# A change to a kernel

A Trainium2 kernel in Tile for eight cores. Each change is traced through the code before it is run; then its result is given, and at the end why.

## The kernel

This version passes the check below.

~~~python
import concourse.bass as bass
import concourse.tile as tile
from concourse import mybir
AF = mybir.ActivationFunctionType
ALU = mybir.AluOpType
BF = mybir.dt.bfloat16
FH = mybir.dt.float16
F32 = mybir.dt.float32
PSUM = bass.MemoryType.PSUM
ALLC = ("core_a", "core_b", "hbm")
CHUNKS = [256, 256]
L = 512
NE = 4
def input_shard_spec():
    return {
        "L0_attn_x": (("core_b", "hbm"), None, None),
        "L0_attn_dt_proj_w": ("core_a", None),
        "L0_attn_dt_proj_b": ("core_a",),
        "L0_attn_A_log": ("core_a", None),
        "L0_attn_D": ("core_a",),
        "L0_ffn_w1": (ALLC, None, None),
        "L0_ffn_b1": (ALLC, None),
        "L0_ffn_w2": (ALLC, None, None),
        "L0_ffn_ln_g": (ALLC, None),
        "L0_ffn_ln_b": (ALLC, None),
    }
def col(ap):
    return ap.unsqueeze(1)
def kernel(tc, ins, outs):
    nc = tc.nc
    out = outs[0]
    I = {k.replace("L0_attn_", "").replace("L0_ffn_", ""): v for k, v in ins.items()}
    V, S, G, P, Y = nc.vector, nc.scalar, nc.gpsimd, nc.tensor, nc.sync
    offs = [sum(CHUNKS[:i]) for i in range(len(CHUNKS))]
    NCH = len(CHUNKS)
    with tc.tile_pool(name="w", bufs=1) as w, \
            tc.tile_pool(name="k", bufs=2) as kp, \
            tc.tile_pool(name="ps", bufs=1, space=PSUM) as pp, \
            tc.manual_schedule():
        def psA(shape, dt=F32):
            return pp.tile(shape, dt, name="pa", tag="a", bufs=3)
        def psM(shape, dt=F32):
            return pp.tile(shape, dt, name="pm", tag="m", bufs=3)
        def psB(shape, dt=F32):
            return pp.tile(shape, dt, name="pb", tag="b", bufs=1)
        def sb(shape, dt, name):
            return w.tile(shape, dt, name=name)
        idb = sb([128, 128], BF, "idb")
        V.memset(idb[:], 1.0)
        wrm = sb([128, 512], BF, "wrm")
        V.memset(wrm[:], 0.0)
        xt = sb([128, 4, 128], BF, "xt")
        xsrc = I["x"][0].rearrange("(t p) d -> p t d", p=128)
        win = sb([128, 4, 128], BF, "win")
        cw = sb([128, 2, 4], BF, "cw")
        cb = sb([128, 2], BF, "cb")
        gb = sb([128, 2], BF, "gb")
        Al = sb([128, 16], BF, "Al")
        tD = sb([128, 2], BF, "tD")
        dtw = sb([128, 8], BF, "dtw")
        xpH = sb([128, 2, 256], BF, "xpH")
        xpD = sb([8, 256], BF, "xpD")
        w1n = sb([128, 4, 128], BF, "w1n")
        w2n = sb([128, 512], BF, "w2n")
        s3 = sb([128, 6], BF, "s3")
        opn = sb([128, 256], BF, "opn")
        cn = sb([8, 128], BF, "cn")
        b2r = sb([1, 1024], BF, "b2r")
        Y.dma_start(xt[:, 0:2], xsrc[:, 0:2])
        S.dma_start(xt[:, 2:4], xsrc[:, 2:4])
        G.dma_start(cw[:], I["conv_w"].rearrange("(h p) k -> p h k", p=128))
        S.preload_act_table_set("natural_log_exp_and_others")
        Y.dma_start(win[:], I["in_proj_w"].rearrange("(t p) d -> p t d", p=128))
        S.dma_start(gb[:, 0:1], col(I["ln_gamma"][:]))
        S.dma_start(gb[:, 1:2], col(I["ln_beta"][:]))
        Y.dma_start(Al[:], I["A_log"][:, :])
        G.affine_select(idb[:], idb[:], pattern=[[-1, 128]], compare_op=ALU.is_equal, fill=0.0, base=0,
                        channel_multiplier=1)
        Y.dma_start(xpH[:, 0, :], I["x_proj_w"][8:24, :].unsqueeze(0).to_broadcast([8, 16, 256]))
        Y.dma_start(xpH[:, 1, :], I["x_proj_w"][24:40, :].unsqueeze(0).to_broadcast([8, 16, 256]))
        Y.dma_start(dtw[:], I["dt_proj_w"][:, :])
        Y.dma_start(xpD[:], I["x_proj_w"][0:8, :])
        Y.dma_start(cb[:], I["conv_b"].rearrange("(h p) -> p h", p=128))
        Y.dma_start(tD[:, 0:1], col(I["dt_proj_b"][:]))
        Y.dma_start(tD[:, 1:2], col(I["D"][:]))
        Y.dma_start(w1n[:], I["w1"][0].rearrange("(t p) d -> p t d", p=128))
        Y.dma_start(w2n[:], I["w2"][0])
        Y.dma_start(s3[:, 0:1], col(I["ln_g"][0]))
        Y.dma_start(s3[:, 1:2], col(I["ln_b"][0]))
        Y.dma_start(s3[:, 2:6], I["b1"][0].rearrange("(t p) -> p t", p=128))
        Y.dma_start(opn[:], I["out_proj_w"][:, :])
        Y.dma_start(cn[:], I["centroids"][:, :])
        Y.dma_start(b2r[:], I["b2"][:, :].rearrange("e d -> (e d)").unsqueeze(0))
        hv = V.partition_id() // 4
        hp = P.partition_id() // 4
        eps = sb([128, 2], F32, "eps")
        V.memset(eps[:, 0:1], 1e-5)
        V.memset(eps[:, 1:2], 1e-10)
        idh = sb([128, 128], FH, "idh")
        V.tensor_copy(idh[:], idb[:])
        Z = sb([128, 248], FH, "Z")
        V.memset(Z[:], 0.0)
        V.memset(Z[:, 120:128], 1.0)
        G.affine_select(Z[:, 120:128], Z[:, 120:128], pattern=[[-16, 8]], compare_op=ALU.is_ge, fill=0.0, base=0,
                        channel_multiplier=1)
        G.affine_select(Z[:, 120:128], Z[:, 120:128], pattern=[[16, 8]], compare_op=ALU.is_ge, fill=0.0, base=15,
                        channel_multiplier=-1)
        ones1 = sb([1, 128], BF, "ones1")
        V.memset(ones1[:], 1.0)
        hT = sb([128, L + 3], FH, "hT")
        V.memset(hT[:, 0:3], 0.0)
        yr = [sb([128, 8, c // 8], FH, f"yr{i}") for i, c in enumerate(CHUNKS)]
        fall = [sb([c // 2, 8, 128], BF, f"fall{i}") for i, c in enumerate(CHUNKS)]
        rr = [sb([128, 8, c // 8], FH, f"rr{i}") for i, c in enumerate(CHUNKS)]
        Wall = sb([128, 8, 1028], BF, "Wall")
        with tc.collective(replica_groups=[list(range(8))],
                           shared_outs=[Wall[:]] + [t[:] for t in rr] + [t[:] for t in yr] + [t[:] for t in fall],
                           sems=1 + 3 * NCH) as cc:
            def send(i, dst, src, **kw):
                n = cc.remote_dma_broadcast_einops(dst, src, remote_sem=cc.sems[i], **kw)
                cc.wait_inc(cc.sems[i], n, acquire=[dst])
            def warm(n):
                pw = psB([128, 512])
                for _ in range(n):
                    P.matmul(pw[:], lhsT=wrm[:, 0:128], rhs=wrm[:], start=True, stop=True)
            warm(8)
            dg = sb([128, 2, 4, 128], BF, "dg")
            Wk = sb([128, 2, 4, 128], FH, "Wk")
            for hh in range(2):
                G.tensor_tensor(dg[:, hh], idb[:].unsqueeze(1).to_broadcast([128, 4, 128]),
                                cw[:, hh].unsqueeze(2).to_broadcast([128, 4, 128]), ALU.mult)
            st = sb([128, 4, 6], F32, "st")
            mv = sb([128, 4, 2], F32, "mv")
            for t in range(4):
                V.bn_stats(st[:, t, :], xt[:, t, :])
                V.bn_aggr(mv[:, t, :], st[:, t, :])
            lv = sb([128, 2, 4], F32, "lv")
            rs = sb([128, 2, 4], F32, "rs")
            Ae = sb([128, 16], F32, "Ae")
            S.activation(Ae[:], Al[:], AF.Exp)
            S.activation(lv[:, 0, :], mv[:, :, 1], AF.Ln, bias=eps[:, 1:2], scale=1.0 + 1e-5)
            S.activation(lv[:, 1, :], mv[:, :, 1], AF.Ln, bias=eps[:, 0:1])
            S.activation(rs[:], lv[:], AF.Exp, scale=-0.5)
            S.preload_act_table_set("silu_and_others")
            gbf = sb([128, 2], F32, "gbf")
            V.tensor_copy(gbf[:], gb[:])
            Ab = sb([128, 16], BF, "Ab")
            V.tensor_scalar(Ab[:], Ae[:], -1.0, None, ALU.mult)
            wzn = sb([128, 128], BF, "wzn")
            V.tensor_copy(wzn[:], win[:, bass.ds(hv + 2, 1), :].rearrange("p a b -> p (a b)"))
            hk = sb([128, 4, 128], FH, "hk")
            for t in range(4):
                V.tensor_scalar(hk[:, t, :], xt[:, t, :], mv[:, t, 0:1], rs[:, 0, t:t + 1], ALU.subtract, ALU.mult)
            pk = []
            for hh in range(2):
                pk.append(psM([128, 512]))
                P.matmul(pk[hh][:], lhsT=win[:, hh, :], rhs=dg[:, hh].rearrange("p a b -> p (a b)"), start=True, stop=True)
            pz = psM([128, 128], BF)
            P.transpose(pz[:], wzn[:], idb[:])
            pT = psA([128, 512], FH)
            for t in range(4):
                P.transpose(pT[:, t * 128:(t + 1) * 128], hk[:, t, :], idh[:])
            wz = sb([128, 128], BF, "wz")
            S.activation(wz[:], pz[:], AF.Copy)
            S.activation(Wk[:, 0].rearrange("p a b -> p (a b)"), pk[0][:], AF.Copy)
            V.tensor_scalar(hT[:, 3:], pT[:], gbf[:, 0:1], gbf[:, 1:2], ALU.mult, ALU.add)
            V.tensor_copy(Wk[:, 1].rearrange("p a b -> p (a b)"), pk[1][:])
            warm(2)
            cbf = sb([128, 2], F32, "cbf")
            V.tensor_copy(cbf[:], cb[:])
            xc = sb([128, 2, L], FH, "xc")
            zs = sb([128, L], FH, "zs")
            pzz = psA([128, L])
            P.matmul(pzz[:], lhsT=wz[:], rhs=hT[:, 3:], start=True, stop=True)
            S.activation(zs[:], pzz[:], AF.Silu)
            for hh in range(2):
                px = psA([128, L])
                for k in range(4):
                    P.matmul(px[:], lhsT=Wk[:, hh, k, :], rhs=hT[:, k:k + L], start=(k == 0), stop=(k == 3))
                S.activation(xc[:, hh, :], px[:], AF.Silu, bias=cbf[:, hh:hh + 1])
            S.preload_act_table_set("softplus")
            selA = sb([128, 16, 8, 16], BF, "selA")
            selE = sb([128, NE, 8, 16], FH, "selE")
            if NE:
                G.tensor_copy(selE[:].rearrange("p g j s -> p (g j) s"),
                              idb[:, 0:8 * NE].unsqueeze(2).to_broadcast([128, 8 * NE, 16]))
            for q in range(4):
                G.tensor_tensor(selA[:, 4 * q:4 * q + 4].rearrange("p g j s -> p (g j) s"),
                                idb[:, 32 * q:32 * q + 32].unsqueeze(2).to_broadcast([128, 32, 16]),
                                Ab[:].unsqueeze(1).to_broadcast([128, 32, 16]), ALU.mult)
            tDf = sb([128, 2], F32, "tDf")
            V.tensor_copy(tDf[:], tD[:])
            dD = sb([128, 128], FH, "dD")
            V.tensor_scalar(dD[:], idh[:], tDf[:, 1:2], 1.0 / 64, ALU.mult, ALU.mult)
            pd = psM([8, 128], BF)
            P.transpose(pd[:], dtw[:], idb[:])
            dtwT = sb([8, 128], BF, "dtwT")
            V.tensor_copy(dtwT[:], pd[:])
            px4 = psM([128, 4, 128], BF)
            for k in range(2):
                for hh in range(2):
                    P.transpose(px4[:, k * 2 + hh, :], xpH[:, k, hh * 128:hh * 128 + 128], idb[:])
            xpT = sb([128, 4, 128], BF, "xpT")
            V.tensor_copy(xpT[:], px4[:])
            pw = psM([128, 2, 128])
            for hh in range(2):
                P.matmul(pw[:, hh, :], lhsT=xpD[:, hh * 128:hh * 128 + 128], rhs=dtwT[:], start=True, stop=True)
            Wdt = sb([128, 2, 128], FH, "Wdt")
            V.tensor_copy(Wdt[:], pw[:])
            rk = sb([128, 4, 128], FH, "rk")
            for t in range(4):
                V.tensor_scalar(rk[:, t, :], xt[:, t, :], mv[:, t, 0:1], rs[:, 1, t:t + 1], ALU.subtract, ALU.mult)
            V.tensor_tensor(rk[:], rk[:], xt[:], ALU.add)
            pdt = psM([128, L])
            pB = psA([128, L])
            pC = psA([128, L])
            for hh in range(2):
                P.matmul(pdt[:], lhsT=Wdt[:, hh, :], rhs=xc[:, hh, :], start=(hh == 0), stop=(hh == 1))
            for k, pbc in ((0, pB), (1, pC)):
                for hh in range(2):
                    P.matmul(pbc[:], lhsT=xpT[:, 2 * k + hh, :], rhs=xc[:, hh, :], start=(hh == 0), stop=(hh == 1))
            Bs = sb([128, L], FH, "Bs")
            Cs = sb([128, L], FH, "Cs")
            sp = sb([128, L], F32, "sp")
            dth = sb([128, 2, L], BF, "dth")
            du = sb([128, L], FH, "du")
            V.tensor_scalar(Bs[:], pB[:], 0.125, None, ALU.mult)
            V.tensor_copy(Cs[:], pC[:])
            for c in range(NCH):
                sl = slice(offs[c], offs[c] + CHUNKS[c])
                S.activation(sp[:, sl], pdt[:, sl], AF.Softplus, bias=tDf[:, 0:1])
                V.scalar_tensor_tensor(du[:, sl], sp[:, sl], 0.125,
                                       xc[:, bass.ds(hv, 1), sl].rearrange("p a b -> p (a b)"), ALU.mult, ALU.mult)
                V.tensor_copy(dth[:, 0, sl], sp[:, sl])
                V.tensor_tensor(dth[:, 1, sl], sp[:, sl], dth[:, 0, sl], ALU.subtract)
            S.preload_act_table_set("natural_log_exp_and_others")
            dub = sb([128, 16, L], FH, "dub")
            for c in range(NCH):
                c0, n = offs[c], CHUNKS[c]
                for g in range(NE if c == 0 else 0, 16):
                    Y.dma_start(dub[:, g, c0:c0 + n],
                                du[8 * g:8 * g + 8, c0:c0 + n].unsqueeze(1).to_broadcast([8, 16, n]))
            pr = psM([128, 512], FH)
            for t in range(4):
                P.transpose(pr[:, t * 128:(t + 1) * 128], rk[:, t, :], idh[:])
            rT = sb([128, 512], FH, "rT")
            def prep_r():
                S.activation(rT[:], pr[:], AF.Copy)
                for c in range(NCH):
                    c0, n = offs[c], CHUNKS[c]
                    send(1 + 2 * NCH + c, rr[c][:], rT[:, c0:c0 + n].rearrange("p (s f) -> p s f", s=8),
                         rearrange="R p S f -> S p R f")
            s3f = sb([128, 6], F32, "s3f")
            pay = sb([128, 1028], BF, "pay")
            w1T = sb([128, 512], BF, "w1T")
            def prep_w1():
                p1 = psM([128, 512], BF)
                for t in range(4):
                    P.transpose(p1[:, t * 128:(t + 1) * 128], w1n[:, t, :], idb[:])
                G.tensor_copy(s3f[:], s3[:])
                S.activation(w1T[:], p1[:], AF.Copy)
                S.activation(pay[:, 0:512], p1[:], AF.Copy, scale=s3f[:, 0:1])
            def prep_w2():
                p2 = psM([128, 512], BF)
                for t in range(4):
                    P.transpose(p2[:, t * 128:(t + 1) * 128], w2n[:, t * 128:(t + 1) * 128], idb[:])
                S.activation(pay[:, 512:1024], p2[:], AF.Copy)
                p3 = psM([128, 4])
                for t in range(4):
                    P.matmul(p3[:, t:t + 1], lhsT=w1T[:, t * 128:(t + 1) * 128], rhs=s3[:, 1:2], start=True, stop=True)
                V.tensor_tensor(pay[:, 1024:1028], p3[:], s3f[:, 2:6], ALU.add)
            def send_w():
                send(0, Wall[:], pay[:], repeat="R p f -> S p R f")
            cf = sb([8, 128], F32, "cf")
            cst = sb([8, 8], F32, "cst")
            ch = sb([8, 2, 128], FH, "ch")
            rid = sb([128, 144], FH, "rid")
            oT = sb([128, 2, 144], FH, "oT")
            def prep_c():
                V.bn_stats(cst[:, 0:6], cn[:])
                V.bn_aggr(cst[:, 6:8], cst[:, 0:6])
                V.tensor_scalar(cf[:], cn[:], cst[:, 6:7], None, ALU.subtract)
                V.tensor_copy(ch[:, 0, :], cf[:])
                V.tensor_tensor(ch[:, 1, :], cf[:], ch[:, 0, :], ALU.subtract)
                V.tensor_copy(rid[:, 0:128], idh[:])
            def prep_o():
                pcc = psM([128, 2, 8], FH)
                for k in range(2):
                    P.transpose(pcc[:, k, :], ch[:, k, :], idh[0:8, 0:8])
                S.activation(rid[:, 128:144], pcc[:].rearrange("p a b -> p (a b)"), AF.Copy)
                po = psM([128, 2, 128], BF)
                for hh in range(2):
                    P.transpose(po[:, hh, :], opn[:, hh * 128:(hh + 1) * 128], idb[:])
                S.activation(oT[:, :, 0:128], po[:], AF.Copy, scale=64.0)
            def prep_m():
                pm2 = psM([128, 2, 8])
                for hh in range(2):
                    for k in range(2):
                        P.matmul(pm2[:, hh, :], lhsT=opn[:, hh * 128:(hh + 1) * 128],
                                 rhs=rid[:, 128 + 8 * k:136 + 8 * k], start=(k == 0), stop=(k == 1))
                V.tensor_scalar(oT[:, :, 128:136], pm2[:], 64.0, None, ALU.mult)
                V.scalar_tensor_tensor(oT[:, :, 136:144], pm2[:], 64.0, oT[:, :, 128:136], ALU.mult, ALU.subtract)
            bT = sb([8, 4, 128], BF, "bT")
            def prep_b():
                pb = psM([8, 4, 128], BF)
                for t in range(4):
                    P.transpose(pb[:, t, :], Wall[:, :, 1024 + t], idb[:])
                S.activation(bT[:], pb[:], AF.Copy)
            hs, yz, yps, pas = {}, {}, {}, {}
            seq = []
            for c in range(NCH):
                per = 512 // CHUNKS[c]
                seq += [(c, g0, per) for g0 in range(0, 16, per)]
            def decay(i):
                c, g0, per = seq[i]
                n, c0 = CHUNKS[c], offs[c]
                pa = psA([128, per * n])
                for j in range(per):
                    for k in range(2):
                        P.matmul(pa[:, j * n:(j + 1) * n], lhsT=selA[:, g0 + j].rearrange("p j s -> p (j s)"),
                                 rhs=dth[:, k, c0:c0 + n], start=(k == 0), stop=(k == 1))
                S.activation(pa[:], pa[:], AF.Exp)
                pas[i] = pa
            bts = {}
            def inputs_b(i):
                c, g0, per = seq[i]
                n, c0 = CHUNKS[c], offs[c]
                b = kp.tile([128, per, n], F32, name="bb", tag="bb", bufs=4)
                if c == 0 and g0 < NE:
                    pe = psM([128, per * n])
                    for j in range(per):
                        P.matmul(pe[:, j * n:(j + 1) * n], lhsT=selE[:, g0 + j].rearrange("p j s -> p (j s)"),
                                 rhs=du[:, c0:c0 + n], start=True, stop=True)
                    V.tensor_tensor(b[:], pe[:].rearrange("p (a b) -> p a b", a=per),
                                    Bs[:, c0:c0 + n].unsqueeze(1).to_broadcast([128, per, n]), ALU.mult)
                else:
                    G.tensor_tensor(b[:], dub[:, g0:g0 + per, c0:c0 + n],
                                    Bs[:, c0:c0 + n].unsqueeze(1).to_broadcast([128, per, n]), ALU.mult)
                bts[i] = b
            ylast = []
            def scans(i):
                c, g0, per = seq[i]
                n, c0 = CHUNKS[c], offs[c]
                if g0 == 0:
                    hs[c] = kp.tile([128, 16, n], FH, name=f"hs{c}", tag="hs")
                for j in range(per):
                    g = g0 + j
                    init = 0.0 if c == 0 else hs[c - 1][:, g, CHUNKS[c - 1] - 1:CHUNKS[c - 1]]
                    V.tensor_tensor_scan(hs[c][:, g, :], pas[i][:, j * n:(j + 1) * n], bts[i][:, j, :], init,
                                         ALU.mult, ALU.add)
                hC = kp.tile([128, per, n], FH, name="hC", tag="hC", bufs=3)
                V.tensor_tensor(hC[:], hs[c][:, g0:g0 + per, :],
                                Cs[:, c0:c0 + n].unsqueeze(1).to_broadcast([128, per, n]), ALU.mult)
                ylast.append((i, hC))
            def ysum():
                i, hC = ylast.pop(0)
                c, g0, per = seq[i]
                n, c0 = CHUNKS[c], offs[c]
                if g0 == 0:
                    yps[c] = psM([128, n])
                    P.matmul(yps[c][:], lhsT=dD[:], rhs=xc[:, bass.ds(hp, 1), c0:c0 + n], start=True, stop=False)
                for j in range(per):
                    g = g0 + j
                    P.matmul(yps[c][:], lhsT=Z[:, 120 - 8 * g:248 - 8 * g], rhs=hC[:, j, :], start=False,
                             stop=(g == 15))
            def gate(c):
                n, c0 = CHUNKS[c], offs[c]
                yz[c] = kp.tile([128, n], FH, name="yz", tag="yz")
                V.tensor_tensor(yz[c][:], yps[c][:], zs[:, c0:c0 + n], ALU.mult)
            def exchange(c):
                send(1 + c, yr[c][:], yz[c][:].rearrange("p (s f) -> p s f", s=8), rearrange="R p S f -> S p R f")
            def post(c):
                n, c0 = CHUNKS[c], offs[c]
                T, F = n // 2, n // 8
                d = {}
                N = min(512, 8 * T)
                def t_(shape, dt, name):
                    d[name] = kp.tile(shape, dt, name=name, tag=name)
                    return d[name]
                def s_proj():
                    px1 = d["px1"] = psM([T, 136])
                    lts = [yr[c][:, 4 * hh:4 * hh + 4, :].rearrange("p b f -> p (b f)") for hh in range(2)]
                    lr = rr[c][:, 0:4, :].rearrange("p b f -> p (b f)")
                    P.matmul(px1[:], lhsT=lr, rhs=rid[:, 0:136], start=True, stop=False)
                    P.matmul(px1[:, 128:136], lhsT=lr, rhs=rid[:, 136:144], start=False, stop=False)
                    for hh in range(2):
                        P.matmul(px1[:], lhsT=lts[hh], rhs=oT[:, hh, 0:136], start=False, stop=False)
                        P.matmul(px1[:, 128:136], lhsT=lts[hh], rhs=oT[:, hh, 136:144], start=False, stop=(hh == 1))
                def s_stats():
                    px1 = d["px1"]
                    s = t_([T, 48], F32, "ss")
                    V.bn_stats(s[:, 0:6], px1[:, 0:128])
                    V.bn_aggr(s[:, 6:8], s[:, 0:6])
                    S.activation(s[:, 16:17], s[:, 7:8], AF.Ln, bias=eps[0:T, 1:2], scale=1.0 + 1e-5)
                    S.activation(s[:, 17:18], s[:, 7:8], AF.Ln, bias=eps[0:T, 0:1])
                    S.activation(s[:, 18:20], s[:, 16:18], AF.Exp, scale=-0.5)
                    V.max(s[:, 8:16], px1[:, 128:136])
                    oh = t_([T, 8], BF, "oh")
                    V.tensor_scalar(oh[:], px1[:, 128:136], s[:, 8:9], None, ALU.is_equal)
                    D = t_([T, 8, T], BF, "D")
                    V.tensor_tensor(D[:], idb[0:T, 0:T].unsqueeze(1).to_broadcast([T, 8, T]),
                                    oh[:].unsqueeze(2).to_broadcast([T, 8, T]), ALU.mult)
                def s_mask():
                    px1, s, oh, D = d["px1"], d["ss"], d["oh"], d["D"]
                    xh = t_([T, 128], BF, "xh")
                    V.tensor_scalar(xh[:], px1[:, 0:128], s[:, 6:7], s[:, 18:19], ALU.subtract, ALU.mult)
                    V.tensor_scalar(s[:, 20:21], s[:, 8:9], s[:, 19:20], -80.0, ALU.mult, ALU.max)
                    po_ = psM([8, T], BF)
                    P.transpose(po_[:], oh[:], idb[0:T, 0:T])
                    pxm = psB([128, 8 * T])
                    for k in range(8 * T // N):
                        P.matmul(pxm[:, k * N:(k + 1) * N], lhsT=xh[:],
                                 rhs=D[:].rearrange("p e t -> p (e t)")[:, k * N:(k + 1) * N], start=True, stop=True)
                    S.activation(s[:, 21:22], s[:, 20:21], AF.Exp, scale=-1.0)
                    xm = t_([128, 8 * T], BF, "xm")
                    for k in range(8 * T // N):
                        S.activation(xm[:, k * N:(k + 1) * N], pxm[:, k * N:(k + 1) * N], AF.Copy)
                    ohT = t_([8, T], BF, "ohT")
                    V.tensor_copy(ohT[:], po_[:])
                def s_l1():
                    s, oh, xm, ohT, px1 = d["ss"], d["oh"], d["xm"], d["ohT"], d["px1"]
                    ph = psM([128, 4, T])
                    for t in range(4):
                        P.matmul(ph[:, t, :], lhsT=bT[:, t, :], rhs=ohT[:], start=True, stop=False)
                        for e in range(8):
                            P.matmul(ph[:, t, :], lhsT=Wall[:, e, t * 128:(t + 1) * 128],
                                     rhs=xm[:, e * T:(e + 1) * T], start=False, stop=(e == 7))
                    hr = t_([128, 4, T], BF, "hr")
                    S.activation(hr[:], ph[:], AF.Relu)
                    V.tensor_scalar(s[:, 22:23], s[:, 21:22], 1.0, None, ALU.add)
                    V.reciprocal(s[:, 23:24], s[:, 22:23])
                    V.tensor_scalar(s[:, 24:32], oh[:], s[:, 23:24], None, ALU.mult)
                    base = t_([T, 128], F32, "base")
                    V.tensor_scalar(base[:], px1[:, 0:128], s[:, 6:7], s[:, 19:20], ALU.subtract, ALU.mult)
                    V.tensor_tensor(base[:], px1[:, 0:128], base[:], ALU.add)
                def s_l2():
                    po2 = d["po2"] = psB([T, 8, 128])
                    for k in range(2):
                        P.matmul(po2[:, 4 * k:4 * k + 4, :].rearrange("p a b -> p (a b)"), lhsT=ones1[:, 0:T],
                                 rhs=b2r[:, 512 * k:512 * k + 512], start=True, stop=False)
                        for t in range(4):
                            P.matmul(po2[:, 4 * k:4 * k + 4, :], lhsT=d["hr"][:, t, :],
                                     rhs=Wall[:, 4 * k:4 * k + 4, 512 + t * 128:640 + t * 128], start=False,
                                     stop=(t == 3))
                def s_sel():
                    sel = t_([T, 8, 128], BF, "sel")
                    pf = d["pf"] = psM([T, 128])
                    for k in range(2):
                        V.tensor_tensor(sel[:, 4 * k:4 * k + 4], d["po2"][:, 4 * k:4 * k + 4],
                                        d["ss"][:, 24 + 4 * k:28 + 4 * k].unsqueeze(2).to_broadcast([T, 4, 128]), ALU.mult)
                        for e in range(4 * k, 4 * k + 4):
                            P.matmul(pf[:], lhsT=idb[0:T, 0:T], rhs=sel[:, e, :], start=(e == 0), stop=(e == 7))
                def s_out():
                    fin = t_([T, 128], BF, "fin")
                    V.tensor_tensor(fin[:], d["pf"][:], d["base"][:], ALU.add)
                    send(1 + NCH + c, fall[c][:], fin[:], repeat="R p f -> S p R f")
                    for b in range(4):
                        (Y if b < 2 else S).dma_start(out[b, c0:c0 + n, :].rearrange("(r f) d -> f r d", r=8),
                                                      fall[c][b * F:(b + 1) * F])
                return [s_proj, s_stats, s_mask, s_l1, s_l2, s_sel, s_out]
            NS = len(seq)
            todo = {1: [prep_r, prep_c], 2: [prep_w1], 3: [prep_w2], 4: [send_w, prep_o], 5: [prep_m]}
            pending = []
            firstof = {c: min(i for i, q in enumerate(seq) if q[0] == c) for c in range(NCH)}
            for i in range(NE // seq[0][2]):
                inputs_b(i)
            for i in range(2):
                decay(i)
            for i in range(2):
                if i >= NE // seq[0][2]:
                    inputs_b(i)
            for i in range(NS):
                c, g0, per = seq[i]
                if i + 2 < NS:
                    decay(i + 2)
                    if not (i + 2 < NE // seq[0][2]):
                        inputs_b(i + 2)
                scans(i)
                if i and seq[i][0] == seq[i - 1][0] and len(ylast) > 1:
                    ysum()
                if i + 1 == NS or seq[i + 1][0] != c:
                    while ylast:
                        ysum()
                    gate(c)
                    exchange(c)
                    if c == 0:
                        pass
                    pending += post(c)
                    skip = 1
                    continue
                for f in todo.get(i, []):
                    f()
                if c == 1 and i == firstof[1]:
                    prep_b()
                if pending and i > firstof[c]:
                    pending.pop(0)()
            while pending:
                pending.pop(0)()
~~~

## The check

Each version is built for the chip and then run in the instruction-level simulator with its race detector on. The run must end, and the outputs must be finite and agree with the reference within bounds. A version can fail by a data race, a semaphore race, a deadlock, NaN or inf, wrong values, a read of memory that it has not written, or a refusal by the build. The simulator fills memory that was never written with NaN and refuses most reads of bytes that still belong to an earlier tile. Tile gives a tile its slot at its first write; tiles of one tag take their slots in the order in which the code first writes them, while other ready work may be reordered; a deadlock over slots is found when the kernel is built.

## Change 1, to the kernel above

~~~diff
--- before.py
+++ after.py
@@ -65,14 +65,14 @@
         s3 = sb([128, 6], BF, "s3")
         opn = sb([128, 256], BF, "opn")
         cn = sb([8, 128], BF, "cn")
-        b2r = sb([1, 1024], BF, "b2r")
+        b2r = sb([8, 128], BF, "b2r")
         Y.dma_start(xt[:, 0:2], xsrc[:, 0:2])
         S.dma_start(xt[:, 2:4], xsrc[:, 2:4])
-        G.dma_start(cw[:], I["conv_w"].rearrange("(h p) k -> p h k", p=128))
-        S.preload_act_table_set("natural_log_exp_and_others")
-        Y.dma_start(win[:], I["in_proj_w"].rearrange("(t p) d -> p t d", p=128))
+        Y.dma_start(cw[:], I["conv_w"].rearrange("(h p) k -> p h k", p=128))
+        S.dma_start(win[:], I["in_proj_w"].rearrange("(t p) d -> p t d", p=128))
         S.dma_start(gb[:, 0:1], col(I["ln_gamma"][:]))
         S.dma_start(gb[:, 1:2], col(I["ln_beta"][:]))
+        S.preload_act_table_set("natural_log_exp_and_others")
         Y.dma_start(Al[:], I["A_log"][:, :])
         G.affine_select(idb[:], idb[:], pattern=[[-1, 128]], compare_op=ALU.is_equal, fill=0.0, base=0,
                         channel_multiplier=1)
@@ -90,7 +90,7 @@
         Y.dma_start(s3[:, 2:6], I["b1"][0].rearrange("(t p) -> p t", p=128))
         Y.dma_start(opn[:], I["out_proj_w"][:, :])
         Y.dma_start(cn[:], I["centroids"][:, :])
-        Y.dma_start(b2r[:], I["b2"][:, :].rearrange("e d -> (e d)").unsqueeze(0))
+        Y.dma_start(b2r[:], I["b2"][:, :])
         hv = V.partition_id() // 4
         hp = P.partition_id() // 4
         eps = sb([128, 2], F32, "eps")
@@ -105,8 +105,6 @@
                         channel_multiplier=1)
         G.affine_select(Z[:, 120:128], Z[:, 120:128], pattern=[[16, 8]], compare_op=ALU.is_ge, fill=0.0, base=15,
                         channel_multiplier=-1)
-        ones1 = sb([1, 128], BF, "ones1")
-        V.memset(ones1[:], 1.0)
         hT = sb([128, L + 3], FH, "hT")
         V.memset(hT[:, 0:3], 0.0)
         yr = [sb([128, 8, c // 8], FH, f"yr{i}") for i, c in enumerate(CHUNKS)]
@@ -133,14 +131,16 @@
             mv = sb([128, 4, 2], F32, "mv")
             for t in range(4):
                 V.bn_stats(st[:, t, :], xt[:, t, :])
+            for t in range(4):
                 V.bn_aggr(mv[:, t, :], st[:, t, :])
             lv = sb([128, 2, 4], F32, "lv")
             rs = sb([128, 2, 4], F32, "rs")
             Ae = sb([128, 16], F32, "Ae")
             S.activation(Ae[:], Al[:], AF.Exp)
             S.activation(lv[:, 0, :], mv[:, :, 1], AF.Ln, bias=eps[:, 1:2], scale=1.0 + 1e-5)
+            S.activation(rs[:, 0, :], lv[:, 0, :], AF.Exp, scale=-0.5)
             S.activation(lv[:, 1, :], mv[:, :, 1], AF.Ln, bias=eps[:, 0:1])
-            S.activation(rs[:], lv[:], AF.Exp, scale=-0.5)
+            S.activation(rs[:, 1, :], lv[:, 1, :], AF.Exp, scale=-0.5)
             S.preload_act_table_set("silu_and_others")
             gbf = sb([128, 2], F32, "gbf")
             V.tensor_copy(gbf[:], gb[:])
@@ -161,11 +161,22 @@
             for t in range(4):
                 P.transpose(pT[:, t * 128:(t + 1) * 128], hk[:, t, :], idh[:])
             wz = sb([128, 128], BF, "wz")
+            S.activation(Wk[:, 0].rearrange("p a b -> p (a b)"), pk[0][:], AF.Copy)
             S.activation(wz[:], pz[:], AF.Copy)
-            S.activation(Wk[:, 0].rearrange("p a b -> p (a b)"), pk[0][:], AF.Copy)
-            V.tensor_scalar(hT[:, 3:], pT[:], gbf[:, 0:1], gbf[:, 1:2], ALU.mult, ALU.add)
+            V.tensor_scalar(hT[:, 3:3 + 256], pT[:, 0:256], gbf[:, 0:1], gbf[:, 1:2], ALU.mult, ALU.add)
+            S.activation(hT[:, 3 + 256:], pT[:, 256:512], AF.Identity, scale=gbf[:, 0:1], bias=gbf[:, 1:2])
             V.tensor_copy(Wk[:, 1].rearrange("p a b -> p (a b)"), pk[1][:])
-            warm(2)
+            pd = psM([8, 128], BF)
+            P.transpose(pd[:], dtw[:], idb[:])
+            dtwT = sb([8, 128], BF, "dtwT")
+            px4 = psM([128, 4, 128], BF)
+            for k in range(2):
+                for hh in range(2):
+                    P.transpose(px4[:, k * 2 + hh, :], xpH[:, k, hh * 128:hh * 128 + 128], idb[:])
+            xpT = sb([128, 4, 128], BF, "xpT")
+            Wdt = sb([128, 2, 128], FH, "Wdt")
+            V.tensor_copy(dtwT[:], pd[:])
+            V.tensor_copy(xpT[:], px4[:])
             cbf = sb([128, 2], F32, "cbf")
             V.tensor_copy(cbf[:], cb[:])
             xc = sb([128, 2, L], FH, "xc")
@@ -178,6 +189,11 @@
                 for k in range(4):
                     P.matmul(px[:], lhsT=Wk[:, hh, k, :], rhs=hT[:, k:k + L], start=(k == 0), stop=(k == 3))
                 S.activation(xc[:, hh, :], px[:], AF.Silu, bias=cbf[:, hh:hh + 1])
+                if hh == 0:
+                    pw = psM([128, 2, 128])
+                    for k in range(2):
+                        P.matmul(pw[:, k, :], lhsT=xpD[:, k * 128:k * 128 + 128], rhs=dtwT[:], start=True, stop=True)
+                    V.tensor_copy(Wdt[:], pw[:])
             S.preload_act_table_set("softplus")
             selA = sb([128, 16, 8, 16], BF, "selA")
             selE = sb([128, NE, 8, 16], FH, "selE")
@@ -192,54 +208,53 @@
             V.tensor_copy(tDf[:], tD[:])
             dD = sb([128, 128], FH, "dD")
             V.tensor_scalar(dD[:], idh[:], tDf[:, 1:2], 1.0 / 64, ALU.mult, ALU.mult)
-            pd = psM([8, 128], BF)
-            P.transpose(pd[:], dtw[:], idb[:])
-            dtwT = sb([8, 128], BF, "dtwT")
-            V.tensor_copy(dtwT[:], pd[:])
-            px4 = psM([128, 4, 128], BF)
-            for k in range(2):
-                for hh in range(2):
-                    P.transpose(px4[:, k * 2 + hh, :], xpH[:, k, hh * 128:hh * 128 + 128], idb[:])
-            xpT = sb([128, 4, 128], BF, "xpT")
-            V.tensor_copy(xpT[:], px4[:])
-            pw = psM([128, 2, 128])
-            for hh in range(2):
-                P.matmul(pw[:, hh, :], lhsT=xpD[:, hh * 128:hh * 128 + 128], rhs=dtwT[:], start=True, stop=True)
-            Wdt = sb([128, 2, 128], FH, "Wdt")
-            V.tensor_copy(Wdt[:], pw[:])
             rk = sb([128, 4, 128], FH, "rk")
             for t in range(4):
                 V.tensor_scalar(rk[:, t, :], xt[:, t, :], mv[:, t, 0:1], rs[:, 1, t:t + 1], ALU.subtract, ALU.mult)
             V.tensor_tensor(rk[:], rk[:], xt[:], ALU.add)
+            cf = sb([8, 128], F32, "cf")
+            cst = sb([8, 8], F32, "cst")
+            ch = sb([8, 2, 128], FH, "ch")
+            rid = sb([128, 144], FH, "rid")
+            oT = sb([128, 2, 144], FH, "oT")
+            V.bn_stats(cst[:, 0:6], cn[:])
+            V.bn_aggr(cst[:, 6:8], cst[:, 0:6])
+            V.tensor_scalar(cf[:], cn[:], cst[:, 6:7], None, ALU.subtract)
+            V.tensor_copy(ch[:, 0, :], cf[:])
+            V.tensor_tensor(ch[:, 1, :], cf[:], ch[:, 0, :], ALU.subtract)
+            V.tensor_copy(rid[:, 0:128], idh[:])
             pdt = psM([128, L])
-            pB = psA([128, L])
-            pC = psA([128, L])
+            pBC = psB([128, 2, L])
+            pB, pC = pBC[:, 0, :], pBC[:, 1, :]
             for hh in range(2):
                 P.matmul(pdt[:], lhsT=Wdt[:, hh, :], rhs=xc[:, hh, :], start=(hh == 0), stop=(hh == 1))
             for k, pbc in ((0, pB), (1, pC)):
                 for hh in range(2):
-                    P.matmul(pbc[:], lhsT=xpT[:, 2 * k + hh, :], rhs=xc[:, hh, :], start=(hh == 0), stop=(hh == 1))
+                    P.matmul(pbc, lhsT=xpT[:, 2 * k + hh, :], rhs=xc[:, hh, :], start=(hh == 0), stop=(hh == 1))
             Bs = sb([128, L], FH, "Bs")
             Cs = sb([128, L], FH, "Cs")
             sp = sb([128, L], F32, "sp")
             dth = sb([128, 2, L], BF, "dth")
             du = sb([128, L], FH, "du")
-            V.tensor_scalar(Bs[:], pB[:], 0.125, None, ALU.mult)
-            V.tensor_copy(Cs[:], pC[:])
             for c in range(NCH):
                 sl = slice(offs[c], offs[c] + CHUNKS[c])
                 S.activation(sp[:, sl], pdt[:, sl], AF.Softplus, bias=tDf[:, 0:1])
+            S.preload_act_table_set("natural_log_exp_and_others")
+            def after_dt(c):
+                sl = slice(offs[c], offs[c] + CHUNKS[c])
                 V.scalar_tensor_tensor(du[:, sl], sp[:, sl], 0.125,
                                        xc[:, bass.ds(hv, 1), sl].rearrange("p a b -> p (a b)"), ALU.mult, ALU.mult)
                 V.tensor_copy(dth[:, 0, sl], sp[:, sl])
                 V.tensor_tensor(dth[:, 1, sl], sp[:, sl], dth[:, 0, sl], ALU.subtract)
-            S.preload_act_table_set("natural_log_exp_and_others")
+                V.tensor_scalar(Bs[:, sl], pBC[:, 0, sl], 0.125, None, ALU.mult)
+            after_dt(0)
             dub = sb([128, 16, L], FH, "dub")
-            for c in range(NCH):
+            def spread(c):
                 c0, n = offs[c], CHUNKS[c]
                 for g in range(NE if c == 0 else 0, 16):
-                    Y.dma_start(dub[:, g, c0:c0 + n],
+                    (S if c == 0 and g in (NE + 1, NE + 3) else Y).dma_start(dub[:, g, c0:c0 + n],
                                 du[8 * g:8 * g + 8, c0:c0 + n].unsqueeze(1).to_broadcast([8, 16, n]))
+            spread(0)
             pr = psM([128, 512], FH)
             for t in range(4):
                 P.transpose(pr[:, t * 128:(t + 1) * 128], rk[:, t, :], idh[:])
@@ -271,18 +286,6 @@
                 V.tensor_tensor(pay[:, 1024:1028], p3[:], s3f[:, 2:6], ALU.add)
             def send_w():
                 send(0, Wall[:], pay[:], repeat="R p f -> S p R f")
-            cf = sb([8, 128], F32, "cf")
-            cst = sb([8, 8], F32, "cst")
-            ch = sb([8, 2, 128], FH, "ch")
-            rid = sb([128, 144], FH, "rid")
-            oT = sb([128, 2, 144], FH, "oT")
-            def prep_c():
-                V.bn_stats(cst[:, 0:6], cn[:])
-                V.bn_aggr(cst[:, 6:8], cst[:, 0:6])
-                V.tensor_scalar(cf[:], cn[:], cst[:, 6:7], None, ALU.subtract)
-                V.tensor_copy(ch[:, 0, :], cf[:])
-                V.tensor_tensor(ch[:, 1, :], cf[:], ch[:, 0, :], ALU.subtract)
-                V.tensor_copy(rid[:, 0:128], idh[:])
             def prep_o():
                 pcc = psM([128, 2, 8], FH)
                 for k in range(2):
@@ -359,6 +362,7 @@
                 if g0 == 0:
                     yps[c] = psM([128, n])
                     P.matmul(yps[c][:], lhsT=dD[:], rhs=xc[:, bass.ds(hp, 1), c0:c0 + n], start=True, stop=False)
+                P.matmul(yps[c][:], lhsT=wrm[:, 0:128], rhs=wrm[:, 0:n], start=False, stop=False)
                 for j in range(per):
                     g = g0 + j
                     P.matmul(yps[c][:], lhsT=Z[:, 120 - 8 * g:248 - 8 * g], rhs=hC[:, j, :], start=False,
@@ -374,6 +378,7 @@
                 T, F = n // 2, n // 8
                 d = {}
                 N = min(512, 8 * T)
+                last = c == NCH - 1
                 def t_(shape, dt, name):
                     d[name] = kp.tile(shape, dt, name=name, tag=name)
                     return d[name]
@@ -398,8 +403,15 @@
                     oh = t_([T, 8], BF, "oh")
                     V.tensor_scalar(oh[:], px1[:, 128:136], s[:, 8:9], None, ALU.is_equal)
                     D = t_([T, 8, T], BF, "D")
-                    V.tensor_tensor(D[:], idb[0:T, 0:T].unsqueeze(1).to_broadcast([T, 8, T]),
-                                    oh[:].unsqueeze(2).to_broadcast([T, 8, T]), ALU.mult)
+                    def mkD(eng, e0, e1):
+                        eng.tensor_tensor(D[:, e0:e1], idb[0:T, 0:T].unsqueeze(1).to_broadcast([T, e1 - e0, T]),
+                                          oh[:, e0:e1].unsqueeze(2).to_broadcast([T, e1 - e0, T]), ALU.mult)
+                    if last:
+                        mkD(G, 5, 8)
+                        mkD(V, 0, 5)
+                        warm(7)
+                    else:
+                        mkD(G, 0, 8)
                 def s_mask():
                     px1, s, oh, D = d["px1"], d["ss"], d["oh"], d["D"]
                     xh = t_([T, 128], BF, "xh")
@@ -407,6 +419,8 @@
                     V.tensor_scalar(s[:, 20:21], s[:, 8:9], s[:, 19:20], -80.0, ALU.mult, ALU.max)
                     po_ = psM([8, T], BF)
                     P.transpose(po_[:], oh[:], idb[0:T, 0:T])
+                    ohT = t_([8, T], BF, "ohT")
+                    V.tensor_copy(ohT[:], po_[:])
                     pxm = psB([128, 8 * T])
                     for k in range(8 * T // N):
                         P.matmul(pxm[:, k * N:(k + 1) * N], lhsT=xh[:],
@@ -414,61 +428,70 @@
                     S.activation(s[:, 21:22], s[:, 20:21], AF.Exp, scale=-1.0)
                     xm = t_([128, 8 * T], BF, "xm")
                     for k in range(8 * T // N):
-                        S.activation(xm[:, k * N:(k + 1) * N], pxm[:, k * N:(k + 1) * N], AF.Copy)
-                    ohT = t_([8, T], BF, "ohT")
-                    V.tensor_copy(ohT[:], po_[:])
+                        if last and k:
+                            V.tensor_copy(xm[:, k * N:(k + 1) * N], pxm[:, k * N:(k + 1) * N])
+                        else:
+                            S.activation(xm[:, k * N:(k + 1) * N], pxm[:, k * N:(k + 1) * N], AF.Copy)
                 def s_l1():
                     s, oh, xm, ohT, px1 = d["ss"], d["oh"], d["xm"], d["ohT"], d["px1"]
                     ph = psM([128, 4, T])
+                    hr = t_([128, 4, T], BF, "hr")
                     for t in range(4):
                         P.matmul(ph[:, t, :], lhsT=bT[:, t, :], rhs=ohT[:], start=True, stop=False)
                         for e in range(8):
                             P.matmul(ph[:, t, :], lhsT=Wall[:, e, t * 128:(t + 1) * 128],
                                      rhs=xm[:, e * T:(e + 1) * T], start=False, stop=(e == 7))
-                    hr = t_([128, 4, T], BF, "hr")
-                    S.activation(hr[:], ph[:], AF.Relu)
+                        if t % 2:
+                            S.activation(hr[:, t - 1:t + 1], ph[:, t - 1:t + 1], AF.Relu)
                     V.tensor_scalar(s[:, 22:23], s[:, 21:22], 1.0, None, ALU.add)
                     V.reciprocal(s[:, 23:24], s[:, 22:23])
-                    V.tensor_scalar(s[:, 24:32], oh[:], s[:, 23:24], None, ALU.mult)
+                    gt = t_([T, 8], BF, "gt")
+                    V.tensor_scalar(gt[:], oh[:], s[:, 23:24], None, ALU.mult)
+                    V.tensor_scalar(s[:, 24:25], s[:, 19:20], 1.0, None, ALU.add)
+                    V.scalar_tensor_tensor(s[:, 25:26], s[:, 6:7], -1.0, s[:, 19:20], ALU.mult, ALU.mult)
                     base = t_([T, 128], F32, "base")
-                    V.tensor_scalar(base[:], px1[:, 0:128], s[:, 6:7], s[:, 19:20], ALU.subtract, ALU.mult)
-                    V.tensor_tensor(base[:], px1[:, 0:128], base[:], ALU.add)
+                    S.activation(base[:], px1[:, 0:128], AF.Identity, scale=s[:, 24:25], bias=s[:, 25:26])
                 def s_l2():
+                    pg = psM([8, T], BF)
+                    P.transpose(pg[:], d["gt"][:], idb[0:T, 0:T])
+                    gtT = t_([8, T], BF, "gtT")
+                    V.tensor_copy(gtT[:], pg[:])
                     po2 = d["po2"] = psB([T, 8, 128])
                     for k in range(2):
-                        P.matmul(po2[:, 4 * k:4 * k + 4, :].rearrange("p a b -> p (a b)"), lhsT=ones1[:, 0:T],
-                                 rhs=b2r[:, 512 * k:512 * k + 512], start=True, stop=False)
                         for t in range(4):
                             P.matmul(po2[:, 4 * k:4 * k + 4, :], lhsT=d["hr"][:, t, :],
-                                     rhs=Wall[:, 4 * k:4 * k + 4, 512 + t * 128:640 + t * 128], start=False,
+                                     rhs=Wall[:, 4 * k:4 * k + 4, 512 + t * 128:640 + t * 128], start=(t == 0),
                                      stop=(t == 3))
                 def s_sel():
                     sel = t_([T, 8, 128], BF, "sel")
                     pf = d["pf"] = psM([T, 128])
+                    P.matmul(pf[:], lhsT=d["gtT"][:], rhs=b2r[:], start=True, stop=False)
                     for k in range(2):
                         V.tensor_tensor(sel[:, 4 * k:4 * k + 4], d["po2"][:, 4 * k:4 * k + 4],
-                                        d["ss"][:, 24 + 4 * k:28 + 4 * k].unsqueeze(2).to_broadcast([T, 4, 128]), ALU.mult)
+                                        d["gt"][:, 4 * k:4 * k + 4].unsqueeze(2).to_broadcast([T, 4, 128]), ALU.mult)
                         for e in range(4 * k, 4 * k + 4):
-                            P.matmul(pf[:], lhsT=idb[0:T, 0:T], rhs=sel[:, e, :], start=(e == 0), stop=(e == 7))
+                            P.matmul(pf[:], lhsT=idb[0:T, 0:T], rhs=sel[:, e, :], start=False, stop=(e == 7))
                 def s_out():
                     fin = t_([T, 128], BF, "fin")
                     V.tensor_tensor(fin[:], d["pf"][:], d["base"][:], ALU.add)
                     send(1 + NCH + c, fall[c][:], fin[:], repeat="R p f -> S p R f")
                     for b in range(4):
-                        (Y if b < 2 else S).dma_start(out[b, c0:c0 + n, :].rearrange("(r f) d -> f r d", r=8),
+                        (Y if b < 2 or not last else S).dma_start(out[b, c0:c0 + n, :].rearrange("(r f) d -> f r d", r=8),
                                                       fall[c][b * F:(b + 1) * F])
                 return [s_proj, s_stats, s_mask, s_l1, s_l2, s_sel, s_out]
             NS = len(seq)
-            todo = {1: [prep_r, prep_c], 2: [prep_w1], 3: [prep_w2], 4: [send_w, prep_o], 5: [prep_m]}
+            todo = {1: [prep_r], 2: [prep_w1], 3: [prep_w2], 4: [send_w, prep_o], 5: [prep_m]}
             pending = []
             firstof = {c: min(i for i, q in enumerate(seq) if q[0] == c) for c in range(NCH)}
-            for i in range(NE // seq[0][2]):
-                inputs_b(i)
             for i in range(2):
                 decay(i)
             for i in range(2):
-                if i >= NE // seq[0][2]:
-                    inputs_b(i)
+                inputs_b(i)
+            sl0 = slice(0, CHUNKS[0])
+            V.tensor_copy(Cs[:, sl0], pBC[:, 1, sl0])
+            after_dt(1)
+            spread(1)
+            V.tensor_copy(Cs[:, CHUNKS[0]:], pBC[:, 1, CHUNKS[0]:])
             for i in range(NS):
                 c, g0, per = seq[i]
                 if i + 2 < NS:
@@ -494,5 +517,6 @@
                     prep_b()
                 if pending and i > firstof[c]:
                     pending.pop(0)()
+            warm(7)
             while pending:
                 pending.pop(0)()
~~~

### Trace

1. Hunks in order.
 - `b2r` becomes [8,128]. `cw` moves to the sync queue, `win` to the scalar queue, and the table preload moves later. `ones1` is dropped.
 - The `bn_stats`/`bn_aggr` loops are split, and `rs` is computed in halves.
 - `hT` is written by V (columns 3..258) and S (259..514). `warm(2)` is removed. The `pd`, `px4` and `pw` preparation moves up (tag m).
 - The centroid preparation moves ahead of the loop. `pB`/`pC` become one `pBC` on tag b.
 - `after_dt` and `spread` split the per-chunk work, with two `dub` DMAs on S.
 - A zero matmul goes into `ysum`. `D` is built on G, or on G and V. `xm` is split over S and V. `ohT` moves earlier.
 - `gt`/`gtT` replace the gate columns, and the `b2` bias moves into `pf`. `base` moves to S. `warm(7)` appears twice.

2. PSUM space. Tag a holds 3 banks and tag m holds 3. Tag b has one slot; its largest tile, [128,1024] F32, is 4 KiB, or 2 banks. `pBC` [128,2,512] F32 is also 4 KiB. The total is 8 banks, as before. Each `pBC` half fills one bank, so no matmul crosses a bank.

3. Tag b order: `warm(8)`, `pBC`, `pxm`(0), `po2`(0), `warm(7)`, `warm(7)` in `s_stats`(1), `pxm`(1), `po2`(1). Does `pBC` release before `pxm`(0)? Its readers are the `Bs` lines in `after_dt(0)` and `after_dt(1)` and the two `Cs` copies, all ahead of the main loop. With `per`=2, chunk 0 is i=0..7 and chunk 1 is i=8..15. Pops come at i=9..14, six of them, ending with `s_sel`(0), which reads `po2`(0). The first `warm(7)` follows that, so its slot does come free. Warm tiles have no readers and end with their last matmul.

4. Tag m, start: `pk0`, `pk1`, `pz`, `pd`, `px4`, `pw`, `pdt`, `pr`, `pe0`, `pe1`.
 - `pd` needs a free slot, such as `pk0`'s once it is read by the `Wk[:, 0]` copy on S. That copy is now ahead of `wz` and needs only P's earlier matmul.
 - `px4` needs a free slot, such as `pk1`'s once it is read by `V.tensor_copy(Wk[:, 1]...)`. On V this stands before `dtwT`, and it waits on nothing P issues after `px4`.
 - `pw` needs a free slot and `dtwT` written; V writes `dtwT` after `pd`. `pdt` takes `pd`'s place, `pr` takes `px4`'s after `xpT`, and `pe0` takes `pw`'s after `Wdt`.
 - `pe1` needs a free slot, such as `pdt`'s, freed by both softplus activations on S. These precede the S DMAs and the decays, and depend only on `tDf` and the matmuls. No cycle.

5. Tag m in the loop. At i=1 `ysum` first writes `yps[0]` while `pr` is still held until `prep_r`. The `pe` tiles are read by `inputs_b(0)` and `inputs_b(1)` on V before `scans(0)`, so a slot is there. At i=2..5 `yps[0]` plus passing tiles fit. At i=11 `yps[1]`, `px1` and `po_` make three, and `ohT` frees `po_`. `ph` takes that slot. `pg` at i=13 takes the slot freed by `base` reading `px1`, or by `hr` reading `ph`. `pf` at i=14 follows the `gtT` copy. For chunk 1, `gate(1)` has freed `yps[1]` and `s_out`(0) has freed `pf`. Order is satisfiable throughout.

6. Are `inputs_b` calls complete? `NE // per` is 2, so the main loop's guard skips only i+2<2, which never occurs. Calls 0 and 1 are made before the loop and 2..15 within it. Both early calls have g0=0 and 2, below `NE`, so they use `pe` and `du`, not `dub`.

7. Reads before writes for the split chunks. `decay(0)` and `decay(1)` read `dth[:, k, 0:256]`, and `inputs_b` reads `du` and `Bs` at 0..255; `after_dt(0)` wrote all of these. `scans(0)` reads `Cs[:, 0:256]`, written just before. Chunk 1 values come from `after_dt(1)`, `spread(1)` and the second `Cs` copy, all before i=0. `decay(8)` and `inputs_b(8)` come at i=6. `spread(0)` fills g=4..15, with g=5 and 7 on S; G's read of `dub[:, 4:6]` depends on both tiled writes, whose waits Tile forms.

8. Two readers of one bank: V and S both read `pT` (FP16, 1 KiB, one bank). The Trainium skill's PSUM page says two engines on one bank and quadrant collide, reads included. Tile's bank tracker serializes a same-bank pair of engines within a tensor, so this closes. The same covers S reading `ph[:, 0:2]` while P would go on to t=2, and S reading `px1` for `base`. For `pxm`, k=0 and k=1 are separate 2 KiB banks.

9. Accumulation bits. In `ysum` the added `wrm` matmul has `start=False`; on the first call it follows the `dD` matmul with `start=True` on the same [128,256], and `wrm` is zero, so it adds 0. In `ph`, t=2 clears the bank's bits, but t=0,1 have finished their sums and been read. `po2` starts at t==0 for each k, each half being one bank. `pf` starts with the bias matmul, then all eight use `start=False`; nothing else opens in that bank.

10. Arithmetic. The old `base` was x+(x−m)r; the new one is x(1+r)+(−m·r), with `s[:, 24:25]`=1+r and `s[:, 25:26]`=−m·r. Equal. Previously `po2` held h·W2+b2, scaled by the gate and summed. Now `gtT`[8,T] against `b2r`[8,128] gives Σ gate·b2 directly. `gt` in bf16 adds about 2^-9 relative to a result already rounded to bf16 in `sel`. `D` covers experts 5..7 on G and 0..4 on V, or all eight on G: complete.

11. Operand legality. For `D`, G reads only `idb` and `oh`, in SBUF. Each V instruction on `po2`, `pxm` or `pg` has one PSUM tensor input. `gt`, `oh` and `idb` start at partition 0. `P.transpose(pg[:], gt, idb)` is BF throughout. If `conv_w` needed a cast, the sync queue could not do it; `conv_b` and every other weight already load into BF tiles through sync or scalar, so a common bf16 input type is indicated, though the input declaration is not printed.

12. Names moved: `cf`, `cst`, `ch`, `rid` and `oT` are now made earlier; `prep_c` is gone from `todo`, and `rid[:, 0:128]` is still written from `idh`. `ones1` has no remaining use. SBUF shrinks in `b2r` and grows by the small `gt`/`gtT`. Send counts and `cc.sems` indices are unchanged. The first loads reach `xt`, `cw` and `win` before their readers through tiled dependencies.

13. Weighing: no slot cycle, unwritten read or arithmetic change was found. The riskiest new access is the pair of `pT` reads by V and S in one bank, closed by Tile's same-bank ordering on that tile; next is tag b's `pBC`, closed by `V.tensor_copy(Cs[:, CHUNKS[0]:], pBC[:, 1, CHUNKS[0]:])` before the loop. The residual doubt is the unseen `conv_w` type and the bf16 gate. The forecast is that the version passes.

Verdict before the run: it passes the check (chance of passing: 86 in 100).

### Result

The version passed the check.

## Why change 1 passed

A near version read memory that it had not written, or went out of bounds:

~~~text
concourse.bass_interp.WorkerFailure: Worker process crashed during simulation: 1 (exit code 1), 2 (exit code 1), 3 (exit code 1), 4 (exit code 1), 5 (exit code 1), 6 (exit code 1), 7 (exit code 1), 8 (exit code 1)
Worker 1 raised RuntimeError: Attempt to read data for sbuf tensor du_311 (id: 67) accessed memory that's uninitialized
(The other workers' errors are in this exception's `raised`, and on stderr.)
~~~

From that version to this one:

~~~diff
--- before.py
+++ after.py
@@ -250,9 +250,10 @@
             after_dt(0)
             dub = sb([128, 16, L], FH, "dub")
-            for c in range(NCH):
+            def spread(c):
                 c0, n = offs[c], CHUNKS[c]
                 for g in range(NE if c == 0 else 0, 16):
                     (S if c == 0 and g in (NE + 1, NE + 3) else Y).dma_start(dub[:, g, c0:c0 + n],
                                 du[8 * g:8 * g + 8, c0:c0 + n].unsqueeze(1).to_broadcast([8, 16, n]))
+            spread(0)
             pr = psM([128, 512], FH)
             for t in range(4):
@@ -490,4 +491,5 @@
             V.tensor_copy(Cs[:, sl0], pBC[:, 1, sl0])
             after_dt(1)
+            spread(1)
             V.tensor_copy(Cs[:, CHUNKS[0]:], pBC[:, 1, CHUNKS[0]:])
             for i in range(NS):
~~~

In this change `after_dt(0)` writes `du` only for columns 0 to 255, and `after_dt(1)` writes 256 to 511 later, after the first two `decay` and `inputs_b` calls. The DMAs that copy `du` into `dub` therefore have to stand after the write of their source columns; here they are split the same way. This is where the near version broke.

In the passing version `spread(0)` follows `after_dt(0)`, and `spread(1)` follows `after_dt(1)`. Each DMA then has an earlier traced write of its source columns, so Tile makes it wait. The first consumer of the chunk 1 part, `inputs_b(8)`, comes at i=6, well after.

The near version kept `for c in range(NCH):` right after `after_dt(0)`. Its c=1 trips read `du[8 * g:8 * g + 8, 256:512]` before any code wrote them. Tile derives dependencies from accesses already traced, so a write that stands later in the code cannot supply the data; it can only be held behind the read. The message names `du_311` as uninitialized, and the two versions differ only in where the c=1 DMAs stand, so those are the reads it refused. The original kernel ran the same loop safely because its earlier loop over c wrote both halves of `du` first.

The deciding rule comes from the code order and the message.

On a chip. No chip run of this version is shown, and a pass in the simulator leaves that open.

The trace in hindsight. The forecast was right. Step 7 decided it: chunk 1 values come from `after_dt(1)`, `spread(1)` and the second `Cs` copy, all before i=0. It did not spell out that `spread(1)` must stand after `after_dt(1)`, and step 13 ranked `pT` and `pBC` as the riskiest accesses, passing over `du`. The recount agrees: `per` is 2, six pops at i=9 to 14, `inputs_b(8)` at i=6, eight PSUM banks. Step 11 rested on the unprinted type of `conv_w`, and step 10 on the bf16 gate staying within bounds; the pass settles both for this check.

To carry over. When a buffer's producer is split by chunk and one part is moved later, check that every consumer loop over all chunks, DMAs included, is split too or moved behind the last producer part, and that each part stands after its own producer in the code.
